# A change to a kernel

A Trainium2 kernel in raw Bass. Each change is traced through the code before it is run; then its result is given, and at the end why.

## The inputs

From the reference program:

~~~python
kernel_name = 'mk_sandwich_d1_jaxref_r8_52352d'
_drawn_inputs = setup_inputs
def setup_inputs(seed: int=0):
    np.random.seed(seed)
    _w = jnp.asarray
    def _L0_attn_setup():
        import jax, jax.numpy as jnp
        import numpy as np
        import math
        B, T, E = (2, 256, 256)
        G, QPG, D = (4, 4, 128)
        def sinusoidal_pe(t, d, dtype):
            pos = jnp.arange(t, dtype=jnp.float32)[:, None]
            i = jnp.arange(0, d, 2, dtype=jnp.float32)
            inv_freq = jnp.exp(-(jnp.log(10000.0) * i / d))
            ang = pos * inv_freq
            pe = jnp.zeros((t, d), dtype=jnp.float32)
            pe = pe.at[:, 0::2].set(jnp.sin(ang)).at[:, 1::2].set(jnp.cos(ang))
            return pe.astype(dtype)
        key = jax.random.key(seed)
        ks = jax.random.split(key, 6)
        s = lambda fan_in: 1.0 / math.sqrt(fan_in)
        return {'x': jax.random.normal(ks[0], (B, T, E), dtype=jnp.float32), 'wq': jax.random.uniform(ks[1], (E, G * QPG * D), jnp.float32, -s(E), s(E)), 'bq': jax.random.uniform(ks[2], (G * QPG * D,), jnp.float32, -s(E), s(E)), 'wkv': jax.random.uniform(ks[3], (E, 2 * G * D), jnp.float32, -s(E), s(E)), 'bkv': jax.random.uniform(ks[4], (2 * G * D,), jnp.float32, -s(E), s(E)), 'wo': jax.random.uniform(ks[5], (G * QPG * D, E), jnp.float32, -s(G * QPG * D), s(G * QPG * D))}
    _L0_attn_in = _L0_attn_setup()
    def _L0_ffn_setup():
        import jax, jax.numpy as jnp
        import numpy as np
        H = 256
        F = 176
        E = 64
        TOP_K = 6
        CAP = 64
        SCALE = 1.0
        F_SH = 2 * F
        B, S = (1, 256)
        key = jax.random.key(seed)
        ks = jax.random.split(key, 8)
        s = 0.02
        return {'hidden_states': jax.random.normal(ks[0], (B, S, H), jnp.float32), 'gate_w': jax.random.normal(ks[1], (E, H), jnp.float32) * s, 'w_gate': jax.random.normal(ks[2], (E, H, F), jnp.float32) * s, 'w_up': jax.random.normal(ks[3], (E, H, F), jnp.float32) * s, 'w_down': jax.random.normal(ks[4], (E, F, H), jnp.float32) * s, 'sh_gate': jax.random.normal(ks[5], (F_SH, H), jnp.float32) * s, 'sh_up': jax.random.normal(ks[6], (F_SH, H), jnp.float32) * s, 'sh_down': jax.random.normal(ks[7], (H, F_SH), jnp.float32) * s}
    _L0_ffn_in = _L0_ffn_setup()
    _d = {'L0_attn_x': _L0_attn_in['x'], 'L0_attn_wq': _L0_attn_in['wq'], 'L0_attn_bq': _L0_attn_in['bq'], 'L0_attn_wkv': _L0_attn_in['wkv'], 'L0_attn_bkv': _L0_attn_in['bkv'], 'L0_attn_wo': _L0_attn_in['wo'], 'L0_ffn_gate_w': _L0_ffn_in['gate_w'], 'L0_ffn_w_gate': _L0_ffn_in['w_gate'], 'L0_ffn_w_up': _L0_ffn_in['w_up'], 'L0_ffn_w_down': _L0_ffn_in['w_down'], 'L0_ffn_sh_gate': _L0_ffn_in['sh_gate'], 'L0_ffn_sh_up': _L0_ffn_in['sh_up'], 'L0_ffn_sh_down': _L0_ffn_in['sh_down']}
    _x0 = _d['L0_attn_x']
    _d['L0_attn_x'] = jax.random.normal(jax.random.fold_in(jax.random.key(seed), 1), (8, 512, 256), dtype=_x0.dtype)
    del _x0
    return _d
def setup_inputs(seed=0):
    import zlib
    import numpy as np
    out = dict(_drawn_inputs(seed))
    spreads = {}
    factors = {'L0_attn_bq': 2.822,
     'L0_ffn_gate_w': 3.506,
     'L0_ffn_w_gate': 2.861,
     'L0_ffn_w_up': 2.748,
     'L0_ffn_w_down': 2.758}
    for name, (base, spread) in spreads.items():
        noise = np.random.default_rng([zlib.crc32(name.encode()), seed]).standard_normal(out[name].shape)
        drawn = base * np.exp(spread * noise) if base else spread * noise
        out[name] = jnp.asarray(drawn.astype(out[name].dtype))
    for name, factor in factors.items():
        out[name] = (out[name] * factor).astype(out[name].dtype)
    return out
~~~

## The kernel

This version passes the check below. Parts that the changes do not touch are left out, as marked.

~~~python
from contextlib import ExitStack
import concourse.bass as bass
from concourse import mybir
F32 = mybir.dt.float32
F32R = mybir.dt.float32r
BF16 = mybir.dt.bfloat16
I32 = mybir.dt.int32
U32 = mybir.dt.uint32
ALU = mybir.AluOpType
ACT = mybir.ActivationFunctionType
AX = mybir.AxisListType.X
P = 128
TOP_K = 6
CAP = 64
# ... lines 15 to 17 left out
class Chan:
    def __init__(self, bank, full, taken):
        self.bank, self.full, self.taken = bank, full, taken
def build(nc, x, wq, bqT, wkv, bkvT, wo, gwT, w_in, w_out, sgT, suT, sdT, consts, out):
    NB, T, E = x.shape
# ... lines 23 to 27 left out
    NE, F = 2 * w_in.shape[0], w_in.shape[4] // 2
# ... lines 29 to 36 left out
    TRASH = 2 * CAP
# ... lines 38 to 40 left out
    NP = NE // 2
# ... lines 42 to 45 left out
    firsts_dram = nc.dram_tensor("first_tokens", [1, NE // 2 * CAP], F32, kind="Internal").ap()
# ... lines 47 to 55 left out
    with ExitStack() as ctx:
        def sem(name):
            return ctx.enter_context(nc.semaphore(name))
        at = [0]
        base = nc.sbuf_usable_end - nc.sbuf_bytes_remaining
        at[0] = (base + 31) // 32 * 32
        def place(name, shape, dt):
            size = 4 if dt in (F32, F32R, I32, U32) else 2
            for n in shape[1:]:
                size *= n
            t = nc.alloc_sbuf_tensor_at(name, shape, dt, offset=at[0])
            at[0] += (size + 31) // 32 * 32
            return t
        weights_at = at[0]
        wq_h, wq_l = (place(f"wq_{s}", [P, EC, NQ * P], F32R) for s in "hl")
        wkv_h, wkv_l = (place(f"wkv_{s}", [P, EC, 2 * NG * P], F32R) for s in "hl")
        wkv_end = at[0]
        wo_h, wo_l = (place(f"wo_{s}", [P, NQ, E], F32R) for s in "hl")
        weights_end = at[0]
        sg_h, sg_l = (place(f"sg_{s}", [P, EC, FS], F32R) for s in "hl")
        su_h, su_l = (place(f"su_{s}", [P, EC, FS], F32R) for s in "hl")
        sd_h, sd_l = (place(f"sd_{s}", [P, NF, E], F32R) for s in "hl")
# ... lines 78 to 85 left out
        work_at = at[0]
        xn_h, xn_l = (place(f"xn_{s}", [P, EC, T], F32R) for s in "hl")
        k_both = place("k_both", [P, 2, NG, T], F32R)
        k_h, k_l = (k_both[:, s] for s in range(2))
        v_h, v_l = (place(f"v_{s}", [P, TT, NG * P], F32R) for s in "hl")
        heads_at = at[0]
        q_sum = place("q_sum", [P, T], F32)
        q_h, q_l = (place(f"q_{s}", [P, 2, T], F32R) for s in "hl")
# ... lines 94 to 96 left out
        pt_h, pt_l = (place(f"pt_{s}", [P, tri[TT]], F32R) for s in "hl")
# ... lines 98 to 100 left out
        heads_end = at[0]
        xio = place("xio", [P, TT, E], F32)
        stage_at = at[0]
        o_h, o_l = (place(f"o_{s}", [P, T], F32R) for s in "hl")
        ytr_at = at[0]
        ytr = place("ytr", [P, EC, T], F32)
        rows = place("rows", [P, TT, ROW], F32)
        x2_h, x2_l = (place(f"x2_{s}", [P, EC, HT], F32R) for s in "hl")
        sig = place("sig", [P, HT], F32)
        gated = place("act", [P, HT], F32)
        a_h, a_l = (place(f"a_{s}", [P, NF, HT], F32R) for s in "hl")
        stage_end = at[0]
        at[0] = ytr_at
        x2c_h, x2c_l = (place(f"x2c_{s}", [P, EC, HT], F32R) for s in "hl")
        at[0] = stage_end
# ... lines 116 to 121 left out
        keys = place("keys", [P, CAP + T], F32)
        first = place("first", [P, CAP], F32)
# ... lines 124 to 127 left out
        zero_f = keys[:, CAP:CAP + ROW]
# ... lines 129 to 132 left out
        end_at = at[0]
        assert end_at <= nc.sbuf_usable_end, (end_at, nc.sbuf_usable_end)
        at[0] = stage_at
        STG = 2048
        stage = [place(f"stage{i}", [P, STG], F32) for i in range(3)]
        assert at[0] <= stage_end
        at[0] = weights_at
        NW, NWA = 12, 8
        w_gu, w_dn, w_where = [], [], []
        for s in range(NW):
            if s == NWA:
                assert at[0] <= weights_end
                at[0] = work_at
            w_gu.append(place(f"w_gu{s}", [P, 2, EC, 2 * F], F32))
            w_dn.append(place(f"w_dn{s}", [P, 2, 2, E], F32))
            w_where.append(at[0])
        atr = [place(f"atr{i}", [P, 2, P], F32) for i in range(2)]
        assert at[0] <= heads_at
        at[0] = w_where[NWA - 1]
        firsts = [place("firsts0", [P, NP // 2, CAP], F32)]
        assert at[0] <= weights_end
        at[0] = heads_end
        firsts.append(place("firsts1", [P, NP // 2, CAP], F32))
        assert at[0] <= stage_at
        at[0] = stage_at
        NX, ND = 8, 4
        dsum = [place(f"dsum{i}", [P, E], F32) for i in range(ND)]
        at[0] = stage_at
        gate_s, up_s = ([place(f"{n}{k}", [P, HT], F32) for k in range(2)] for n in ("gate_s", "up_s"))
        at[0] = heads_at
        sig_p, act_p = ([place(f"{n}{k}", [P, HT], F32) for k in range(2)] for n in ("sig_p", "act_p"))
        at[0] = heads_at
        xg = [place(f"xg{i}", [P, ROW], F32) for i in range(NX)]
        xt = [place(f"xt{i}", [P, EC, P], F32) for i in range(2)]
        ex = [place(f"ex{i}", [P, F], F32) for i in range(2)]
        half_w = [place(f"half_w{i}", [P, 1], F32) for i in range(2)]
        ag = [place(f"ag{i}", [P, F], F32) for i in range(2)]
        tok2 = place("tok2", [P, 2 * CAP], F32)
# ... lines 171 to 181 stand in the diff
        gated_b = place("act_b", [P, HT], F32)
        assert at[0] <= heads_end, (at[0], heads_end)
        at[0] = heads_at
        fa = [place(f"fa{b}", [P, TT, E], F32) for b in range(NB)]
        fstat = [place(f"fstat{i}", [P, TT, 6], F32) for i in range(2)]
        fmv = [place(f"fmv{i}", [P, TT, 2], F32) for i in range(2)]
        fnw = [place(f"fnw{b}", [P, 2, TT], F32) for b in range(NB)]
        assert at[0] <= end_at, (at[0], end_at)
        at[0] = weights_at
        fb = [place(f"fb{b}", [P, TT, E], F32) for b in range(NB)]
        assert at[0] <= weights_end
        at[0] = work_at
        fx = [place(f"fx{b}", [P, TT, E], F32) for b in range(NB)]
        assert at[0] <= heads_at
        RING = ("s0", "t0", "s1", "t1", "f")
        bank = {n: ctx.enter_context(nc.psum_tensor(f"bank_{n}", [P, 512], F32))
                for n in ("s0", "s1", "t0", "t1", "o", "y0", "y1", "f")}
        lanes = [(a_h, a_l, sig, gated), (ab_h, ab_l, sig_b, gated_b)]
        def plain(ap):
            return ap.bitcast(F32)
        dma_const, dma_zero, dma_x = sem("dma_const"), sem("dma_zero"), sem("dma_x")
        dma_stage = [sem(f"dma_stage{i}") for i in range(3)]
        dma_x2, dma_rows, dma_x2in = sem("dma_x2"), sem("dma_rows"), sem("dma_x2in")
        dma_ffn = [sem(f"dma_ffn{k}") for k in range(2)]
        dma_firsts, dma_firsts_in = sem("dma_firsts"), sem("dma_firsts_in")
        dma_w = [sem(f"dma_w{s}") for s in range(NW)]
        dma_g = [sem(f"dma_g{i}") for i in range(NX)]
        dma_s, dma_out = [sem(f"dma_s{i}") for i in range(2)], sem("dma_out")
        dma_f = [sem(f"dma_f{b}") for b in range(NB)]
        zero_made = sem("zero_made")
        consts_made = sem("consts_made")
        split_high, split_low, rest_low = sem("split_high"), sem("split_low"), sem("rest_low")
        rest_made = sem("rest_made")
        exp_made, row_inv, prob_made = (sem(n) for n in ("exp_made", "row_inv", "prob_made"))
        pt_high, values_in = (sem(n) for n in ("pt_high", "values_in"))
        o_high, o_low, out_in, y0_out, y1_out = (
            sem(n) for n in ("o_high", "o_low", "out_in", "y0_out", "y1_out"))
        pos_high, pos_low = sem("pos_high"), sem("pos_low")
        xn_high, v_high, x2_high = sem("xn_high"), sem("v_high"), sem("x2_high")
        var_made, inv_made = sem("var_made"), sem("inv_made")
        x_normed, y_normed, x2_made, x2_normed = (
            sem(n) for n in ("x_normed", "y_normed", "x2_made", "x2_normed"))
        top_made, mask_made, router_exp, weights_made = (
            sem(n) for n in ("top_made", "mask_made", "router_exp", "weights_made"))
        tanh_raw = sem("tanh_raw")
        tanh_made, gate_made, a_high, a_low = ([sem(f"{n}{k}") for k in range(2)]
                                               for n in ("tanh_made", "gate_made", "a_high", "a_low"))
        shift_made = sem("shift_made")
        tok_made, gates_out, gates_made = (sem(n) for n in ("tok_made", "gates_out", "gates_made"))
        slots_made, slots_turned, index_made = sem("slots_made"), sem("slots_turned"), sem("index_made")
# ... lines 232 to 239 stand in the diff
        ring = [Chan(bank[n], sem(f"{n}_full"), sem(f"{n}_taken")) for n in RING]
        BESIDE = {
            (0, 1): ("v", 0, 0), (1, 0): ("v", 0, 1), (3, 1): ("k", 1), (4, 2): ("v", 1, 0), (5, 2): ("x2t", 0),
            (6, 1): ("rt", 0), (6, 2): ("v", 1, 1), (7, 1): ("k", 2), (7, 2): ("mt", 0), (8, 0): ("gu", 0, 0),
            (8, 1): ("gu", 0, 1), (8, 2): ("gu", 0, 2), (9, 0): ("sd", 0), (9, 1): ("x2t", 1), (9, 2): ("rt", 1),
            (10, 0): ("mt", 1), (10, 1): ("gu", 1, 0), (10, 2): ("gu", 1, 1), (11, 0): ("k", 3),
            (11, 2): ("gu", 1, 2), (13, 1): ("sd", 1), (14, 0): ("tx", 0), (14, 1): ("tx", 1), (15, 0): ("k", 0)}
        QUIET = {
            (2, 3): ("stat1",), (3, 3): ("norm1",), (4, 1): ("stat2",), (5, 1): ("norm2",), (11, 0): ("statx",),
            (13, 1): ("normx",)}
        LATER = [(name, NB - 2, (k,)) for name in ("gu", "sd") for k in range(2)]
        TOKENS = ("x2t", "rt", "mt", "gu", "sd", "stat1", "norm1", "stat2", "norm2")
        AHEAD = ("tx", "statx", "normx")
        RING_ORDER = (("b", 3, 1), ("t", 0, 2), ("s", 3, 0), ("t", 3, 1), ("b", 0, 0), ("b", 1, 0), ("s", 2, 0),
                      ("t", 2, 1), ("s", 1, 0), ("t", 1, 1), ("s", 0, 0), ("b", 2, 0))
        V_ORDER, V_LATE = (3, 2, 1, 0), (2, 3)
        def due(steps, n, ph):
            b, h = divmod(n, NQ)
            if ph == 3 and steps is BESIDE:
                return ("q", n + 2) if n + 2 < N else None
            step = steps.get((h, ph))
            if step is None or n >= N:
                return None
            if step[0] in TOKENS:
                b -= 1
                if (step[0], b, step[1:2]) in LATER:
                    return None
            elif step[0] in AHEAD or step == ("k", 0):
                b += 1
            return (step[0], b, *step[1:]) if 0 <= b < NB else None
        def o_parts(n):
            return [slice(0, T)] if n < N - 1 else [slice(0, HT), slice(HT, T)]
# ... lines 272 to 275 left out
        def picks(n):
# ... lines 277 to 279 left out
            return (b, r) if 0 <= b < LAST and r < CAP // 8 else None
# ... lines 281 to 303 left out
        def use(*step):
            u, place_ = divmod(USE[step], len(ring))
            c = ring[place_]
            return c.bank, c.full, c.taken, u
# ... lines 308 to 341 left out
        def wq_parts(k):
            for c in range(EC):
                cols = slice(k * n, (k + 1) * n)
# ... lines 345 to 382 left out
        def sync_program(sp):
# ... lines 384 to 449 left out
            def load_pair(j):
# ... lines 451 to 454 left out
                for rows_ in (slice(0, SPREAD), slice(SPREAD, F2)):
# ... lines 456 to 474 left out
            sp.dma_start(firsts_dram.rearrange("o (j c) -> (o j) c", c=CAP), tok2[0:NE:2, 0:CAP]
# ... lines 476 to 478 left out
            n = NP // 2 * CAP
            for k in range(2):
                sp.dma_start(firsts[k][CAP:2 * CAP, :, :].rearrange("p j c -> p (j c)"),
                             firsts_dram[:, k * n:(k + 1) * n].to_broadcast([CAP, n])).then_inc(dma_firsts_in, 16)
            store_ffn(LAST, 1)
            store_ffn(LAST, 0)
            for j in range(NW, NP):
                load_pair(j)
            sp.wait_ge(dma_x2, 16 * NB)
            for b in range(NB):
                sp.wait_ge(down_in, NP // NW * NW + 1 + b * 5 // 8)
# ... lines 490 to 492 left out
            def store_out(b, parts=1):
                for k in range(parts):
                    q = slice(TT // parts * k, TT // parts * (k + 1))
# ... lines 496 to 498 left out
            for copy in range(2):
                sp.wait_ge(dma_s[copy], 16 * (NP // 2))
# ... lines 501 to 509 left out
        def tensor_program(pe):
            def mm(o, l, r, start=False, stop=False):
                return pe.matmul(o, l, r, start=start, stop=stop, skip_group_check=True)
            def mm3(o, l, r, start):
                mm(o, l[0], r[0], start=start)
                mm(o, l[0], r[1])
                return mm(o, l[1], r[0], stop=True)
# ... lines 517 to 563 left out
            def scores(n, i):
# ... lines 565 to 573 left out
                if i == 0:
                    mm(bk[:, 0:2 * P].rearrange("p (s k) -> p s k", s=2), q_h[:, r, 0:P], k_both[:, :, g, 0:P], start=True)
                    mm(bk[:, 0:P], q_l[:, r, 0:P], k_h[:, g, 0:P], stop=True).then_inc(full, 1)
# ... lines 577 to 589 left out
            def values(n, j):
# ... lines 591 to 601 left out
                mm3(bank["o"][:, j * P:T], [v[:, j, g * P:(g + 1) * P] for v in (v_h, v_l)],
                    [q[:, inv[j]:inv[j + 1]] for q in (pt_h, pt_l)], start=j == V_ORDER[0]).then_inc(values_in, 1)
            def project_out(n):
# ... lines 605 to 609 left out
                for i in range(TT):
# ... lines 611 to 613 left out
                    last = mm3(bank[f"y{i // 2}"][:, i % 2 * E:(i % 2 + 1) * E],
# ... lines 615 to 626 left out
            def route(b, k):
# ... lines 628 to 634 left out
                for i in range(2):
                    o_ = bk[:, 2 * i * NE:2 * (i + 1) * NE]
                    for c in range(EC):
                        xh, xl = (a[:, c, i * P:(i + 1) * P] for a in (x2h, x2l))
                        mm(o_, xh, gw[:, c, :, :].rearrange("p s n -> p (s n)"), start=c == 0)
                        last = mm(o_[:, 0:NE], xl, gw[:, c, 0, :], stop=c == EC - 1)
# ... lines 641 to 739 left out
            pe.transpose(bank["o"][:, 0:NE], tok2[0:NE, :], ident[0:NE, 0:NE])
            pe.transpose(bank["o"][:, NE:2 * NE], sct2[0:NE, :], ident[0:NE, 0:NE])
            pe.transpose(bank["o"][:, 2 * NE:3 * NE], aside2[0:NE, :], ident[0:NE, 0:NE]).then_inc(slots_turned, 1)
            shared_down(LAST, 0)
            def expert_turn(j):
                bk = bank[f"y{j % 2}"]
# ... lines 746 to 748 left out
                src = xg[j % NX][:, 0:E].rearrange("p (m c) -> p m c", c=EC)
                for c in range(EC):
                    last = pe.transpose(bk[:, c * P:(c + 1) * P], src[:, :, c], ident[:])
                last.then_inc(x_turned, 1)
            def expert_in(j):
                r, bk = j % 2, bank[f"s{j % 2}"]
                if j > 1:
                    pe.wait_ge(act_made, j - 1)
                pe.wait_ge(xt_made, j + 1)
                pe.wait_ge(dma_w[j % NW], 48 * (j // NW + 1))
                for u in range(2):
                    for c in range(EC):
                        last = mm(bk[u * CAP:(u + 1) * CAP, 0:2 * F], xt[r][:, c, u * CAP:(u + 1) * CAP],
                                  w_gu[j % NW][:, u, c, :], start=c == 0, stop=c == EC - 1)
                last.then_inc(gate_in, 1)
            def activations_turn(j):
                r, bk = j % 2, bank["of"[j % 2]]
                if j > 1:
                    pe.wait_ge(atr_made, j - 1)
                pe.wait_ge(act_made, j + 1)
                src = ag[r][:].rearrange("p (m c) -> p m c", c=2)
                for c in range(2):
                    last = pe.transpose(bk[0:F2, c * P:(c + 1) * P], src[:, :, c], ident[:])
                last.then_inc(act_turned, 1)
            def expert_out(j):
                r, bk = j % 2, bank[f"t{j % 2}"]
                if j > 1:
                    pe.wait_ge(d_made, j - 1)
                pe.wait_ge(atr_made, j + 1)
                for u in range(2):
                    for c in range(2):
                        last = mm(bk[u * CAP:(u + 1) * CAP, 0:E], atr[r][0:F2, c, u * CAP:(u + 1) * CAP],
                                  w_dn[j % NW][0:F2, u, c, :], start=c == 0, stop=c == 1)
# ... lines 782 to 790 stand in the diff
            for j in range(NP):
                if j + 1 < NP:
                    expert_in(j + 1)
                activations_turn(j)
                if j + 2 < NP:
                    expert_turn(j + 2)
                if j:
                    add_second(j - 1)
                expert_out(j)
            add_second(NP - 1)
        def scalar_program(act):
            def split(n):
                piece, src, hi, _, scale = parts[n]
                act.wait_ge(dma_stage[pieces[piece][0]], piece_in(piece))
                act.activation(hi, src, ACT.Copy, scale=scale).then_inc(split_high, 1)
            def xn_split(b, c):
                bk, full, _, u = use("tx", b, c)
                act.wait_ge(full, u + 1)
                act.activation(xn_h[:, c, :], bk[:], ACT.Copy).then_inc(xn_high, 1)
            def position(h_, step):
                _, _, taken, u = use(*step)
                act.wait_ge(taken, u + 1)
                act.activation(h_, sum_of(step), ACT.Copy).then_inc(pos_high, 1)
            def make_q(n):
                position(q_h[:, n % 2, :], ("q", n))
            def make_k(b, g):
                position(k_h[:, g, :], ("k", b, g))
            def make_v(b, half, s2):
                bk, full, _, u = use("v", b, half, s2)
                ng = NG // 2
                act.wait_ge(full, u + 1)
                act.activation(v_h[:, 2 * s2:2 * s2 + 2, half * ng * P:(half + 1) * ng * P],
                               bk[:].rearrange("p (s n) -> p s n", s=2), ACT.Copy).then_inc(v_high, 1)
# ... lines 824 to 830 left out
            def turned_high(n, j):
# ... lines 832 to 835 left out
                act.activation(pt_h[:, inv[j]:inv[j + 1]], bk[:, 0:(TT - j) * P], ACT.Copy
                               ).then_inc(pt_high, 1)
            def output_high(n):
                g = n % NQ // QPG
                act.wait_ge(values_in, 4 * n + 4)
                act.activation(o_h[:], bank["o"][:], ACT.Identity, bias=bkv_s[:, 2 * g + 1:2 * g + 2]
                               ).then_inc(o_high, 1)
            def y_out(b):
# ... lines 844 to 849 left out
                act.activation(rows[:, 0:2, 0:E], bank["y0"][:].rearrange("p (i e) -> p i e", i=2), ACT.Copy
                               ).then_inc(y0_out, 1)
            def turn_x2(b, k):
# ... lines 853 to 856 left out
                act.activation(x2_of(b, k)[0][:], bk[:].rearrange("p (c t) -> p c t", c=EC), ACT.Copy
# ... lines 858 to 871 left out
            def gate_high(b, k, n):
# ... lines 873 to 875 left out
                act.activation(lanes[lane][0][0:fn, n, :], lanes[lane][3][0:fn, :], ACT.Copy
# ... lines 877 to 880 left out
            def shared_down(b, k):
# ... lines 882 to 885 left out
                act.activation(ytr[:, k, :].rearrange("p (i e) -> p i e", i=2),
                               bk[:].rearrange("p (i e) -> p i e", i=2), ACT.Copy).then_inc(taken, 1)
# ... lines 888 to 938 left out
            def gate_out(step):
# ... lines 940 to 945 left out
                act.activation(gate_s[r][0:fn, :], bk[0:fn, 0:HT], ACT.Copy)
                act.activation(up_s[r][0:fn, :], bk[0:fn, HT:2 * HT], ACT.Copy, scale=0.5).then_inc(taken, 1)
                act.wait_ge(tanh_raw, step + 1)
                act.activation(s_, s_, ACT.Copy, bias=1.0).then_inc(gates_out, 1)
# ... lines 950 to 955 left out
            def gate_in_high(step):
# ... lines 957 to 960 left out
                act.activation(lanes[lane][0][0:fn, n, :], made[0:fn, :], ACT.Copy).then_inc(a_high[lane], 1)
# ... lines 962 to 978 left out
            for i in range(TT):
                last = act.activation(xio[:, i, :], xio[:, i, :], ACT.Identity, bias=shift[:, i:i + 1])
            last.then_inc(x2_made, 1)
            shared_down(L1, 1)
            gate_out(4)
            gate_in_high(3)
            gate_out(5)
            gate_in_high(4)
            shared_down(L1, 0)
            gate_out(6)
            gate_in_high(5)
            gate_out(7)
            gate_in_high(6)
            gate_out(8)
            gate_in_high(7)
            last_tanh()
            gate_in_high(8)
            shared_down(LAST, 1)
            gate_in_high(9)
            shared_down(LAST, 0)
            def expert_turn(j):
                act.wait_ge(x_turned, j + 1)
                act.activation(xt[j % 2][:, :, :].rearrange("p c n -> p (c n)"), bank[f"y{j % 2}"][:, 0:EC * P],
                               ACT.Copy).then_inc(xt_made, 1)
            def expert_act(j):
                act.wait_ge(gate_in, j + 1)
                act.activation(ex[j % 2][:], bank[f"s{j % 2}"][:, 0:F], ACT.Tanh, scale=0.5).then_inc(gate_tanh, 1)
            def activations_turn(j):
                act.wait_ge(act_turned, j + 1)
                act.activation(atr[j % 2][0:F2, :, :].rearrange("p c n -> p (c n)"), bank["of"[j % 2]][0:F2, 0:2 * P],
                               ACT.Copy).then_inc(atr_made, 1)
            def expert_out(j):
# ... lines 1011 to 1018 stand in the diff
            expert_turn(0)
            expert_turn(1)
            expert_act(0)
            for j in range(NP):
                if j + 1 < NP:
                    expert_act(j + 1)
                activations_turn(j)
                if j + 2 < NP:
                    expert_turn(j + 2)
                if j:
                    first_out(j - 1)
                expert_out(j)
            first_out(NP - 1)
            for b in range(NB):
                act.wait_ge(bias_made, b + 1)
                for k in range(TT if b < LAST else TT // 2):
                    act.activation(fa[b][:, k, :], fa[b][:, k, :], ACT.Identity, scale=fnw[b][:, 0, k:k + 1],
                                   bias=fnw[b][:, 1, k:k + 1]).then_inc(final_normed, 1)
        def vector_program(dve):
            steps = [0]
            def done(instruction):
                steps[0] += 1
                instruction.then_inc(vec_step, 1)
                dve.wait_ge(vec_step, steps[0])
            def split(n):
                _, src, hi, lo, scale = parts[n]
                dve.wait_ge(split_high, n + 1)
                dve.scalar_tensor_tensor(out=lo, in0=src, scalar=scale, in1=plain(hi), op0=ALU.mult, op1=ALU.subtract
                                         ).then_inc(split_low, 1)
            def variance(sources, statt, mvt, nwt):
                n = len(sources)
                for i, s_ in enumerate(sources):
                    last = dve.bn_stats(statt[:, i, :], s_)
                done(last)
# ... lines 1053 to 1062 left out
            def normed(o, s_, i):
                return dve.tensor_scalar(o, s_, mv[:, i, 0:1], nw[:, 0, i:i + 1], ALU.subtract, ALU.mult)
# ... lines 1065 to 1089 left out
            def xn_split(b, c):
                bk, _, taken, _ = use("tx", b, c)
                dve.wait_ge(xn_high, 2 * b + c + 1)
                dve.tensor_tensor(xn_l[:, c, :], bk[:], plain(xn_h[:, c, :]), ALU.subtract).then_inc(taken, 1)
# ... lines 1094 to 1105 left out
            def make_v(b, half, s2):
# ... lines 1107 to 1110 left out
                dve.tensor_tensor(l_, bk[:].rearrange("p (s n) -> p s n", s=2), plain(h_), ALU.subtract
# ... lines 1112 to 1133 left out
            def turned_low(n, j):
# ... lines 1135 to 1137 left out
                dve.tensor_tensor(l_, bk[:, 0:(TT - j) * P], plain(h_), ALU.subtract).then_inc(taken, 1)
            def output_low(n):
                g = n % NQ // QPG
                for cols in o_parts(n):
                    dve.wait_ge(o_high, n + 1)
                    dve.scalar_tensor_tensor(out=o_l[:, cols], in0=bank["o"][:, cols],
                                             scalar=bkv_s[:, 2 * g + 1:2 * g + 2], in1=plain(o_h[:, cols]),
                                             op0=ALU.add, op1=ALU.subtract).then_inc(o_low, 1)
            def y_out(b):
# ... lines 1147 to 1151 left out
                dve.tensor_copy(rows[:, 2:4, 0:E], bank["y1"][:].rearrange("p (i e) -> p i e", i=2)).then_inc(y1_out, 1)
            def turn_x2(b, k):
# ... lines 1154 to 1158 left out
                dve.tensor_tensor(x2l[:], bk[:].rearrange("p (c t) -> p c t", c=EC), plain(x2h[:]), ALU.subtract
                                  ).then_inc(taken, 1)
            def route(b, k):
                bk, full, taken, u = use("rt", b, k)
                k2 = slice(2 * k, 2 * k + 2)
# ... lines 1164 to 1168 left out
                done(dve.tensor_copy(left[:, :, 0:NE], halves[:, :, 1, :]))
# ... lines 1170 to 1173 left out
                done(last)
# ... lines 1175 to 1178 left out
                done(last)
                dve.tensor_scalar(mask[:, k2, :], left[:, :, 0:NE], -BIG, None, ALU.is_equal).then_inc(mask_made, 1)
            def turn_mask(b, k):
                bk, full, taken, u = use("mt", b, k)
                k2 = slice(2 * k, 2 * k + 2)
# ... lines 1184 to 1186 left out
                dve.scalar_tensor_tensor(out=keys[0:NE, CAP + k * HT:CAP + (k + 1) * HT], in0=key_row[0:NE, :],
# ... lines 1188 to 1190 left out
                done(dve.reciprocal(pinv[:, k2], psum_[:, k2]))
# ... lines 1192 to 1195 left out
            def pick(b, r):
# ... lines 1197 to 1201 left out
                done(dve.max(o_, span))
                if r < CAP // 8 - 1:
                    done(dve.match_replace(span, o_, span, 0.0))
                else:
                    done(dve.tensor_copy(keys[0:NE, 0:CAP], first[0:NE, :]))
            def gate_silu(b, k, n):
# ... lines 1208 to 1211 left out
                done(dve.scalar_tensor_tensor(out=s_, in0=s_, scalar=1.0, in1=bk[0:fn, 0:HT], op0=ALU.add,
# ... lines 1213 to 1239 left out
            dve.memset(keys[0:NE, 0:CAP], 0.0)
# ... lines 1241 to 1305 left out
            def y_block(i):
                return bank[f"y{i // 2}"][:, i % 2 * E:(i % 2 + 1) * E]
            def variance_half(blocks, k, statt, mvt):
                for i in half(k):
                    last = dve.bn_stats(statt[:, i, :], blocks(i))
                done(last)
# ... lines 1312 to 1314 left out
            def add_y(k):
# ... lines 1316 to 1319 left out
                done(last)
            def norm_half(k):
                dve.wait_ge(inv_made, VARS.index(("x2", LAST, k)) + 1)
                for i in half(k):
                    last = dve.tensor_scalar(rows[:, i, 0:E], xio[:, i, :], mv2[:, i, 0:1], nw2[:, 0, i:i + 1],
                                             ALU.subtract, ALU.mult)
# ... lines 1326 to 1345 left out
            for r in range(CAP // 8):
                pick(LAST, r)
            key = keys[0:NE, 0:CAP]
            slot = key_row[0:NE, 0:2 * CAP]
            for u in range(2):
                at_ = slice(u * CAP, (u + 1) * CAP)
                tok = dve.tensor_scalar(tok2[0:NE, at_], key, -1.0, float(NT), ALU.mult, ALU.add)
                if not u:
                    tok.then_inc(tok_made, 1)
                last = dve.scalar_tensor_tensor(out=aside2[0:NE, at_], in0=key, scalar=0.0, in1=slot[:, at_],
                                                op0=ALU.is_equal, op1=ALU.mult)
            done(last)
            done(dve.scalar_tensor_tensor(out=sct2[0:NE, :], in0=tok2[0:NE, :], scalar=copy_at[0:NE, 0:1],
                                          in1=aside2[0:NE, :], op0=ALU.add, op1=ALU.subtract))
            dve.scalar_tensor_tensor(out=aside2[0:NE, :], in0=sct2[0:NE, :], scalar=copy_at[0:NE, 1:2],
                                     in1=slot, op0=ALU.subtract, op1=ALU.add).then_inc(slots_made, 1)
            b, k, n = GATES[-1]
            bk, _, _, _ = use("gu", b, k, n)
            lane, fn = lane_of(b, k), FCH[n][1]
            high, low, s_, made = (t[0:fn] for t in lanes[lane])
            dve.wait_ge(gates_out, len(GATES))
            done(dve.scalar_tensor_tensor(out=s_, in0=s_, scalar=1.0, in1=bk[0:fn, 0:HT], op0=ALU.add, op1=ALU.mult))
            dve.wait_ge(gates_made, len(GATES) - 1)
            dve.wait_ge(a_low[lane], NF * nth(b, k))
            dve.scalar_tensor_tensor(out=made, in0=s_, scalar=0.5, in1=bk[0:fn, HT:2 * HT],
                                     op0=ALU.mult, op1=ALU.mult).then_inc(gates_made, 1)
            dve.wait_ge(slots_turned, 1)
            turned = bank["o"][:, 0:3 * NE].rearrange("p (k j two) -> p k j two", k=3, two=2)
            for u in range(2):
                at_ = slice(u * CAP, (u + 1) * CAP)
                dve.tensor_copy(idx_g[at_, :], turned[at_, 0, :, u])
            dve.tensor_copy(idx_s[0:CAP, :], turned[0:CAP, 1, :, 0])
            at_ = slice(CAP, 2 * CAP)
            dve.tensor_copy(second[at_, 0:2, :], turned[at_, 0:2, :, 1])
            dve.tensor_scalar(second[at_, 2, :], turned[at_, 2, :, 1], -1.0, None, ALU.mult).then_inc(index_made, 1)
            dve.wait_ge(index_made, 1)
            dve.wait_ge(a_high[lane], NF * nth(b, k) + n + 1)
            dve.wait_ge(a_low[lane], NF * nth(b, k) + n)
# ... lines 1384 to 1393 stand in the diff
                x_ = ex[r][:]
                dve.wait_ge(dma_g[j % NX], 16 * (j // NX + 1))
                for u in range(2):
                    q = slice(u * CAP, (u + 1) * CAP)
# ... lines 1398 to 1403 stand in the diff
                if j > 1:
                    dve.wait_ge(same_in, j - 1)
                at_ = slice(CAP, 2 * CAP)
                if not j:
                    dve.wait_ge(dma_firsts_in, 32)
                k, m = divmod(j, NP // 2)
                dve.tensor_scalar(same[r][at_, :], firsts[k][at_, m, :], second[at_, 0, j:j + 1], None,
                                  ALU.is_equal).then_inc(same_made, 1)
                dve.wait_ge(same_made, j + 1)
                if j > 1:
                    dve.wait_ge(act_turned, j - 1)
                dve.scalar_tensor_tensor(out=ag[r][:], in0=x_, scalar=half_w[r][:], in1=up, op0=ALU.mult,
                                         op1=ALU.mult).then_inc(act_made, 1)
# ... lines 1417 to 1422 stand in the diff
            def statistics(b):
                dve.wait_ge(sum_dve, b + 1)
                for k in range(TT):
                    last = dve.bn_stats(fstat[b % 2][:, k, :], fa[b][:, k, :])
                last.then_inc(stats_made, 1)
            def aggregates(b):
                for k in range(TT):
                    last = dve.bn_aggr(fmv[b % 2][:, k, :], fstat[b % 2][:, k, :])
                last.then_inc(var_made, 1)
            def bias(b):
                dve.wait_ge(inv_made, len(VARS) + b + 1)
                dve.scalar_tensor_tensor(out=fnw[b][:, 1, :], in0=fmv[b % 2][:, :, 0:1].rearrange("p i o -> p (i o)"),
                                         scalar=-1.0, in1=fnw[b][:, 0, :], op0=ALU.mult, op1=ALU.mult
                                         ).then_inc(bias_made, 1)
            def residual_out(b, parts=1):
                for k in range(parts):
                    dve.wait_ge(final_normed, TT * b + TT // parts * (k + 1))
                    if b == 0:
                        dve.wait_ge(dma_x2in, 16 * NB)
                    q = slice(TT // parts * k, TT // parts * (k + 1))
                    dve.tensor_tensor(fa[b][:, q, :], fa[b][:, q, :], fx[b][:, q, :], ALU.add).then_inc(final_made, 1)
            for b in range(NB):
                add_sums(b)
                statistics(b)
                if b > 1:
                    residual_out(b - 2)
                if b:
                    bias(b - 1)
                dve.wait_ge(stats_made, b + 1)
                aggregates(b)
            bias(LAST)
            residual_out(LAST - 1)
            own = slice(TT // 2, TT)
            for k in range(TT)[own]:
                last = dve.tensor_scalar(fa[LAST][:, k, :], fa[LAST][:, k, :], fmv[LAST % 2][:, k, 0:1],
                                         fnw[LAST][:, 0, k:k + 1], ALU.subtract, ALU.mult)
            done(last)
            dve.wait_ge(final_normed, TT * LAST + TT // 2)
            for q in (slice(0, TT // 2), own):
                dve.tensor_tensor(fa[LAST][:, q, :], fa[LAST][:, q, :], fx[LAST][:, q, :], ALU.add).then_inc(final_made, 1)
        def gpsimd_program(pool):
            steps, variances = [0], [0]
            def done(instruction):
                steps[0] += 1
                instruction.then_inc(pool_step, 1)
                pool.wait_ge(pool_step, steps[0])
            def position(l_, h_, step):
                p_ = POS[step]
                pool.wait_ge(pos_high, p_ + 1)
                for cols in (slice(T - P, T), slice(0, T - P)):
                    pool.tensor_tensor(l_[:, cols], sum_of(step)[:, cols], plain(h_)[:, cols], ALU.subtract
# ... lines 1474 to 1484 left out
            def inverse_root(mvt, nwt, n):
# ... lines 1486 to 1488 left out
                done(pool.tensor_scalar(y, mvt[:, 0:n, 1:2].rearrange("p i o -> p (i o)"), EPS, None, ALU.add))
                pool.tensor_tensor(y, y, minus_half[:, 0:n], ALU.pow).then_inc(inv_made, 1)
            def inverse_root_half(mvt, nwt, k):
                variances[0] += 1
                pool.wait_ge(var_made, variances[0])
                q = slice(2 * k, 2 * k + 2)
                y = nwt[:, 0, q]
                done(pool.tensor_scalar(y, mvt[:, q, 1:2].rearrange("p i o -> p (i o)"), EPS, None, ALU.add))
# ... lines 1497 to 1501 left out
            def gate_low(b, k, n):
# ... lines 1503 to 1505 left out
                pool.tensor_tensor(al[0:fn, n, :], ac[0:fn, :], plain(ah[0:fn, n, :]), ALU.subtract
# ... lines 1507 to 1521 left out
            def split(i):
                if i < len(POOL_PARTS):
# ... lines 1524 to 1526 left out
                    pool.tensor_tensor(lo, src, plain(hi), ALU.subtract).then_inc(rest_low, 1)
            pool.memset(zero_f, 0.0).then_inc(zero_made, 1)
            done(pool.memset(minus_half[:], -0.5))
# ... lines 1530 to 1557 left out
            def gate_product(step):
# ... lines 1559 to 1562 left out
                done(pool.tensor_tensor(s_, s_, gate_s[r][0:fn, :], ALU.mult))
                pool.tensor_tensor(a_, s_, up_s[r][0:fn, :], ALU.mult).then_inc(gates_made, 1)
            def product_low(step):
# ... lines 1566 to 1569 left out
                pool.tensor_tensor(low, act_p[step % 2][0:fn, :], plain(high), ALU.subtract).then_inc(a_low[lane], 1)
# ... lines 1571 to 1573 left out
            gate_product(0)
            gate_product(1)
            gate_low(L1, 1, 0)
            product_low(0)
            gate_low(L1, 0, 0)
            product_low(1)
            for step in range(2, len(GATES) - 1):
                gate_product(step)
                if step > 2:
                    product_low(step - 1)
            product_low(len(GATES) - 2)
            for b, k, n in GATES[-3:-1]:
                pool.wait_ge(a_low[lane_of(b, k)], NF * nth(b, k) + n + 1)
            pool.wait_ge(index_made, 1)
            pool.wait_ge(dma_rows, 16 * NB)
            pool.wait_ge(dma_zero, NZ)
            def gather(j):
                if j >= NX:
                    pool.wait_ge(half_made, j - NX + 1)
                pool.indirect_dma_start(
                    xg[j % NX][:], None, table, bass.IndirectOffsetOnAxis(idx_g[:, j:j + 1].bitcast(U32), 0)
                ).then_inc(dma_g[j % NX], 16)
            def scatter(j):
                if j > 1:
                    pool.wait_ge(dma_s[j % 2], 16 * (j // 2))
                elif not j:
                    pool.wait_ge(dma_ffn[0], 16 * NB)
                    pool.wait_ge(dma_ffn[1], 16 * NB)
                pool.wait_ge(target_made, j + 1)
                pool.wait_ge(d_made, j + 1)
                pool.indirect_dma_start(
                    sums, bass.IndirectOffsetOnAxis(idx_s[:, j:j + 1].bitcast(U32), 0), dsum[j % ND][:], None,
                    compute_op=ALU.add).then_inc(dma_s[j % 2], 16)
# ... lines 1607 to 1615 stand in the diff
        @block.sync
        def _(e):
            sync_program(e)
        @block.gpsimd
        def _(e):
            gpsimd_program(e)
        @block.scalar
        def _(e):
            scalar_program(e)
        @block.vector
        def _(e):
            vector_program(e)
        @block.tensor
        def _(e):
            tensor_program(e)
def shape_constants(T, d, NT, cap):
    import numpy as np
    half = T // 2
    pos = np.arange(T, dtype=np.float32)[:, None]
    i = np.arange(0, d, 2, dtype=np.float32)
    inv_freq = np.exp(-(np.log(np.float32(10000.0)) * i / np.float32(d))).astype(np.float32)
    ang = (pos * inv_freq).astype(np.float32)
    pe = np.zeros((T, d), np.float32)
    pe[:, 0::2], pe[:, 1::2] = np.sin(ang), np.cos(ang)
    ident = np.eye(d, dtype=np.float32)
    pe_t = (pe.T * np.float32(float(d) ** -0.25)).astype(np.float32)
    keys = np.broadcast_to(-np.arange(half, dtype=np.float32), (d, half))
    copy_of = (np.arange(d) // 2 % 2 * (NT + 2 * cap)).astype(np.float32)
    copy_at = np.stack([copy_of, copy_of + NT], axis=1).astype(np.float32)
    causal = np.where(np.arange(d)[None, :] > np.arange(d)[:, None], MASKED, 0.0).astype(np.float32)
    return np.ascontiguousarray(np.concatenate([ident, pe_t, keys, causal, copy_at], axis=1))
def pairs_in(w_gate, w_up):
    import numpy as np
    both = np.concatenate([w_gate, w_up], axis=2)
# ... lines 1650 to 1654 left out
def kernel(**inputs):
# ... lines 1656 to 1660 left out
    B, T, E = x.shape
    nq = a["L0_attn_wq"].shape[1] // P
    arrays = {
# ... lines 1664 to 1675 left out
        "consts": shape_constants(T, P, B * T, CAP),
# ... lines 1677 to 1685 left out
~~~

## The check

Each version is built for the chip and then run in the instruction-level simulator with its race detector on. The run must end, and the outputs must be finite and agree with the reference within bounds. A version can fail by a data race, a semaphore race, a deadlock, NaN or inf, wrong values, a read of memory that it has not written, or a refusal by the build. The simulator fills memory that was never written with NaN and refuses most reads of bytes that still belong to an earlier tile.

## Change 1, to the kernel above

~~~diff
--- before.py
+++ after.py
@@ -171,11 +171,13 @@
         sct2 = place("sct2", [P, 2 * CAP], F32)
         aside2 = place("aside2", [P, 2 * CAP], F32)
         second = place("second", [P, 3, NP], F32)
-        same = [place(f"same{i}", [P, CAP], F32) for i in range(2)]
+        same = [place(f"same{i}", [P, CAP], F32R) for i in range(2)]
         twice = [place(f"twice{i}", [P, 1], F32) for i in range(2)]
         idx_g = place("idx_g", [P, NP], I32)
         idx_s = place("idx_s", [P, NP], I32)
         after_experts = at[0]
+        sec_h, sec_l = (place(f"sec_{s}", [P, E], F32R) for s in "hl")
+        at[0] = after_experts
         x2b_h, x2b_l = (place(f"x2b_{s}", [P, EC, HT], F32R) for s in "hl")
         ab_h, ab_l = (place(f"ab_{s}", [P, NF, HT], F32R) for s in "hl")
         sig_b = place("sig_b", [P, HT], F32)
@@ -232,8 +234,8 @@
         x_turned, xt_made, gate_in, gate_tanh, half_made, act_made, act_turned, atr_made, down_in, d_made = (
             sem(f"e_{n}") for n in ("x_turned", "xt_made", "gate_in", "gate_tanh", "half_made", "act_made",
                                     "act_turned", "atr_made", "down_in", "d_made"))
-        same_made, target_made, second_made, same_in = (
-            sem(f"e_{n}") for n in ("same_made", "target_made", "second_made", "same_in"))
+        same_made, target_made, second_high, second_low, same_in = (
+            sem(f"e_{n}") for n in ("same_made", "target_made", "second_high", "second_low", "same_in"))
         sum_dve, stats_made, bias_made, final_normed, final_made = (
             sem(n) for n in ("sum_dve", "stats_made", "bias_made", "final_normed", "final_made"))
         vec_step, pool_step = sem("vec_step"), sem("pool_step")
@@ -782,9 +784,10 @@
                 last.then_inc(down_in, 1)
             def add_second(j):
                 pe.wait_ge(same_made, j + 1)
-                pe.wait_ge(second_made, j + 1)
-                mm(bank[f"t{j % 2}"][0:CAP, 0:E], same[j % 2][CAP:2 * CAP, :], dsum[j % ND][CAP:2 * CAP, :], stop=True
-                   ).then_inc(same_in, 1)
+                pe.wait_ge(second_low, j + 1)
+                to, at_ = bank[f"t{j % 2}"][0:CAP, 0:E], slice(CAP, 2 * CAP)
+                mm(to, same[j % 2][at_, :], sec_h[at_, :])
+                mm(to, same[j % 2][at_, :], sec_l[at_, :], stop=True).then_inc(same_in, 1)
             expert_turn(0)
             expert_turn(1)
             expert_in(0)
@@ -1011,8 +1014,9 @@
                 if j >= ND:
                     act.wait_ge(dma_s[j % 2], 16 * ((j - ND) // 2 + 1))
                 act.wait_ge(down_in, j + 1)
-                act.activation(dsum[j % ND][CAP:2 * CAP, :], bank[f"t{j % 2}"][CAP:2 * CAP, 0:E], ACT.Copy
-                               ).then_inc(second_made, 1)
+                d_ = bank[f"t{j % 2}"][CAP:2 * CAP, 0:E]
+                act.activation(sec_h[CAP:2 * CAP, :], d_, ACT.Copy).then_inc(second_high, 1)
+                act.activation(dsum[j % ND][CAP:2 * CAP, :], d_, ACT.Copy)
             def first_out(j):
                 act.wait_ge(same_in, j + 1)
                 act.activation(dsum[j % ND][0:CAP, :], bank[f"t{j % 2}"][0:CAP, 0:E], ACT.Copy).then_inc(d_made, 1)
@@ -1384,10 +1388,15 @@
             dve.tensor_tensor(low[:, n, :], made, plain(high[:, n, :]), ALU.subtract).then_inc(a_low[lane], 1)
             def targets(j):
                 r, at_ = j % 2, slice(CAP, 2 * CAP)
-                done(dve.tensor_reduce(twice[r][at_, :], same[r][at_, :], AX, ALU.max))
+                done(dve.tensor_reduce(twice[r][at_, :], plain(same[r][at_, :]), AX, ALU.max))
                 dve.scalar_tensor_tensor(out=idx_s[at_, j:j + 1], in0=twice[r][at_, :], scalar=second[at_, 2, j:j + 1],
                                          in1=second[at_, 1, j:j + 1], op0=ALU.mult, op1=ALU.add
                                          ).then_inc(target_made, 1)
+            def second_rest(j):
+                at_ = slice(CAP, 2 * CAP)
+                dve.wait_ge(second_high, j + 1)
+                dve.tensor_tensor(sec_l[at_, :], bank[f"t{j % 2}"][at_, 0:E], plain(sec_h[at_, :]), ALU.subtract
+                                  ).then_inc(second_low, 1)
             def expert_act(j):
                 r, bk = j % 2, bank[f"s{j % 2}"]
                 gate, up = bk[:, 0:F], bk[:, F:2 * F]
@@ -1398,6 +1407,8 @@
                     e = E + 2 * j + u
                     last = dve.tensor_scalar(half_w[r][q, :], xg[j % NX][q, e:e + 1], 0.5, None, ALU.mult)
                 last.then_inc(half_made, 1)
+                if j > 1:
+                    second_rest(j - 2)
                 dve.wait_ge(half_made, j + 1)
                 dve.wait_ge(gate_tanh, j + 1)
                 dve.scalar_tensor_tensor(out=x_, in0=x_, scalar=1.0, in1=gate, op0=ALU.add, op1=ALU.mult)
@@ -1417,6 +1428,8 @@
             for j in range(NP):
                 expert_act(j)
                 targets(j)
+            second_rest(NP - 2)
+            second_rest(NP - 1)
             def add_sums(b):
                 dve.wait_ge(dma_f[b], 32)
                 dve.tensor_tensor(fa[b][:], fa[b][:], fb[b][:], ALU.add).then_inc(sum_dve, 1)
@@ -1607,9 +1620,9 @@
             for j in range(NX - 1):
                 gather(j)
             for j in range(NP):
-                scatter(j)
                 if j + NX - 1 < NP:
                     gather(j + NX - 1)
+                scatter(j)
             for b in range(NB):
                 inverse_root(fmv[b % 2], fnw[b], TT)
         block = ctx.enter_context(nc.Block())
~~~

### Trace

1. The hunks, in order.
 - Placement: `same` becomes F32R. `sec_h`, `sec_l` ([128, 256] F32R, 1024 B each) are placed at `after_experts`, then `at[0]` is reset, so `x2b_h` shares their bytes.
 - Semaphores: `second_made` is replaced by `second_high` and `second_low`.
 - Tensor `add_second`: one matmul on `dsum` becomes two on `sec_h`, `sec_l`, into `bank t[j%2]`, partitions 0:64.
 - Scalar `expert_out`: `bank t[j%2]`, partitions 64:128, is read twice, into `sec_h` (increments `second_high`) and then into `dsum` (no increment).
 - Vector: `targets` reads `plain(same)`. New `second_rest(j)` reads the same PSUM block and `sec_h` and writes `sec_l`. It is called in `expert_act(j+2)`, and twice after the loop.
 - GpSimd: `gather(j+NX-1)` moves ahead of `scatter(j)`.

2. Placement. Does the new pair overrun or clobber live data? With E = 256 and T = 512, EC = 2 and HT = 256, so `x2b_h` takes 2·256·4 = 2048 B, exactly the pair's 1024 + 1024. No total grows. The matmuls that use `x2b_h` belong to the router and the shared gate/up part, printed steps of which precede the expert loop; the exact lines are left out. The first write of `sec_h` follows `act.wait_ge(down_in, 1)`, set by a matmul after all earlier tensor-queue work. The Trainium skill's TensorE page says matmuls complete in program order, so earlier readers have finished. `fa` covers these bytes later, but its loads follow `dma_s` of the final scatters, which need `d_made`, `same_in` and `second_low`. The overlay closes.

3. Operands. `same` is written as 0.0 or 1.0 by `tensor_scalar` into F32R, which is exact. `sec_h` is a rounded copy, and `sec_l` is the remainder rounded, the split used elsewhere. Both matmul operands are F32R, start at partition 64 with K = 64, and N = 256 fits one bank. Lower-half accumulation has no `start`, as before: the group's own first matmul in `expert_out` had `start=c == 0` on quadrants 0 and 1. The u = 1 group clears quadrants 2 and 3 only, so the partial sums below survive. DVE reads one PSUM input and one SBUF input, which is allowed.

4. Single-buffered `sec_h` and `sec_l`. Is a copy overwritten before it is used? Trip 0: `expert_out(0)` writes `sec_h`, `second_high` = 1; `second_rest(0)` in `expert_act(2)` writes `sec_l`, `second_low` = 1; `add_second(0)` reads both, `same_in` = 1. Trip 1 on the scalar queue: `first_out(0)` waits `same_in >= 1` before `expert_out(1)` writes `sec_h` again. `second_rest(1)` waits `second_high >= 2`, which follows that wait, so `sec_l` is free too. A middle trip j = 16 runs the same with `same_in >= 16`. The last, j = 31 with NP = 32, is served by `second_rest(NP - 1)` after the loop. These reuses are ordered.

5. Deadlock. DVE at `expert_act(2)` waits `second_high >= 1`. That needs ACT trip 0: `expert_act(1)` (`gate_in` 2), `activations_turn(0)`, `expert_turn(2)`, `expert_out(0)`. Tensor trip 0 supplies all of it with `act_made` 1, from DVE `expert_act(0)`. Then DVE waits `same_in >= 1`: tensor trip 1 does `expert_in(2)`, `activations_turn(1)` (`act_made` 2, from `expert_act(1)`), `expert_turn(3)`, `add_second(0)`, whose `second_low` 1 and `same_made` 1 are already out. At the end, `add_second(31)` needs `second_low` 32, the last call. ACT `first_out(30)` needs `same_in` 31 from `add_second(30)`, which needs `second_low` 31 from `second_rest(30)`, which waits only for `second_high` 31. No cycle.

6. Gather order. Can `gather(8)` overwrite `xg[0]` early? At j = 1 it follows `scatter(0)`, which waited `d_made >= 1`; that follows `add_second(0)`, later on the tensor queue than `expert_turn(0)`, the transpose that reads `xg[0]`. It also waits `half_made >= 1`. `gather(7)` at j = 0 fills a fresh slot. At j = 24, `gather(31)` into `xg[7]` follows `d_made` 24, hence `expert_turn(23)`. Closed.

7. `dsum` upper half. Its write no longer carries an increment. `scatter(j)` waits `d_made >= j + 1`, given by `first_out(j)`, a later ACT instruction. The skill calls ACT strict FIFO, so the increment comes behind the upper write. The overwrite at j ≥ 4 still waits on `dma_s`.

8. The two readers of `bank t`. ACT issues `act.activation(sec_h[...], d_, ...).then_inc(second_high, 1)` and then `act.activation(dsum[...], d_, ACT.Copy)`, both reading `bank t[j%2]` partitions 64:128, columns 0:256. DVE waits `second_high >= j + 1` and reads the same block. Is the second ACT read ordered before the DVE read? The increment belongs to the first activation only; the second bears none.

9. Could another wait on the DVE queue cover it? Before `second_rest(j)` in `expert_act(j+2)`, DVE has met `gate_tanh >= j + 2`, from ACT's `expert_act(j+1)`, which stands before `expert_out(j)` in ACT trip j. `same_in >= j` covers only trip j-1. `dma_g` for j+2 concerns gathers issued ahead and does not depend on `expert_out(j)`. For the last call, `second_rest(31)` has only `second_high >= 32`. In the other direction, ACT's second read waits for nothing from `second_rest(j)`. So the pair is unordered on every trip; as soon as `second_high` rises with DVE already waiting, as after the loop, ACT's `dsum` copy and DVE's subtraction run together.

10. Does read against read count? The Trainium skill's PSUM page says ScalarE and VectorE touching one bank and quadrant at once raise `PSUM_COLLISION`, reads against reads included, with wrong data returned. Here the bank and quadrants 2 and 3 coincide. Printed neighbours such as `output_low` wait on the only ACT read of the bank before reading it.

11. The tensor engine's `add_second(j)` writes quadrants 0 and 1 of that bank while ACT may still read 2 and 3. By the same page different quadrants do not collide, so that pair is harmless.

12. Weighing: data lifetimes, waits, placement and precision close. The unordered ACT and DVE reads of `bank t[j%2]` in the same quadrants remain on every trip, a PSUM bank conflict. The forecast is that the race detector reports it; the one doubt is whether it counts two reads as a conflict.

Verdict before the run: it fails with a data race (chance of passing: 25 in 100).

### Result

The version failed with a data race.

~~~text
PsumBankConflict: PSUM bank conflict (core 0): DVE READ(bank_t0) and the earlier Activation READ(bank_t0) both use PSUM bank 2, partitions 64-95, and nothing orders them: the earlier instruction is Activation instruction #1588 and engine DVE is only synchronized with Activation instructions through #1587.
Prior Instruction I-6094 : ACT Activation out=[dt.float32@dsum0_142_set+16384:[[256, 64], [1, 256]]] in=[dt.float32@bank_t0_set+32768:[[512, 64], [1, 256]], 0, 1, 0] func=ActivationFunctionType.Copy 
Current Instruction I-11985 : DVE TensorTensor wait:S[e_second_high]>=1 out=[dt.float32r@sec_l_181_set+16384:[[256, 64], [1, 256]]] in=[dt.float32@bank_t0_set+32768:[[512, 64], [1, 256]], dt.float32@sec_h_180_set+16384:[[256, 64], [1, 256]]] op=AluOpType.subtract  update:S[e_second_low]++1
~~~

## Trying a fix

Steps 8 to 10 found it: Activation instruction #1588 is the unmarked `dsum` copy, and `second_high` covers only #1587, the `sec_h` copy. DVE I-11985 therefore reads `bank_t0`, partitions 64-95, unordered with it. The signal must follow both Activation reads.

~~~diff
--- before.py
+++ after.py
@@ -1016,6 +1016,6 @@
                 act.wait_ge(down_in, j + 1)
                 d_ = bank[f"t{j % 2}"][CAP:2 * CAP, 0:E]
+                act.activation(dsum[j % ND][CAP:2 * CAP, :], d_, ACT.Copy)
                 act.activation(sec_h[CAP:2 * CAP, :], d_, ACT.Copy).then_inc(second_high, 1)
-                act.activation(dsum[j % ND][CAP:2 * CAP, :], d_, ACT.Copy)
             def first_out(j):
                 act.wait_ge(same_in, j + 1)
~~~

With the `dsum` copy first, `second_high` rises behind both reads of the block, on every trip and after the loop. No count or space changes. `scatter(j)` still waits for the later `d_made`, and `sec_h` is still rewritten only after `same_in`. The remaining risk is a hidden fault in the F32R matmuls on partitions 64:128 or in left-out lines; the known orders all close, so a pass is likely. Chance of passing: 88 in 100.

The patched version passed the check.

The run confirms that the swap orders both ACT reads before the DVE read; the patched version was not run on a chip. It cures the fault and keeps every part of the change. It gives up DVE starting its remainder before the `dsum` copy is done. "The signal must follow both Activation reads" is too strong: the `dsum` copy could instead have waited for `second_low`. The two-term matmuls passed only together with the other hunks.

## Why change 1 failed

The deciding rule is on the Trainium skill's PSUM page: two engines on one bank and quadrant at once collide, reads against reads included. Before the change ACT read the upper half once in `expert_out`, and DVE did not read it.

A chip can be harmed (not run): the skill measured `PSUM_COLLISION`, status 1004 and mostly wrong data for ScalarE and VectorE reads that overlap. Whether they overlap on a given trip depends on timing.

The trace in hindsight. The forecast was right. Steps 8 to 10 decided it. The result settles step 12's "the one doubt is whether it counts two reads as a conflict": it does.

Step 9's "`same_in >= j` covers only trip j-1" holds: at `expert_act(j + 2)` the last such wait met is the one in `expert_act(j + 1)`, for `same_in >= j`.

Step 2 rested partly on left-out lines for the readers of `x2b_h`, and NP = 32 follows from 64 experts. The trace named no second fault, and the patched version showed none.

To carry over. When a change adds a second read of a PSUM block on one engine and another engine also reads that bank and quadrant, check that every one of those reads is ordered with the other engine's: for instance, the increment that the other engine waits for sits on the last of them or on a later compute instruction or drain of that engine (not on a trailing nop), or each later read waits until the other engine has read. Two engines reading one bank and quadrant also conflict.
